# A change to a kernel

A Trainium2 kernel in raw Bass. Each change is traced through the code before it is run; then its result is given, and at the end why.

## The inputs

From the reference program:

~~~python
kernel_name = 'mk_adaln_d1_jaxref_r8_700f6c'
~~~

The reference program's inputs, by name, type and shape:

~~~text
L0_attn_hidden_states: float32 [4, 1024, 128]
L0_attn_Wqkv: float32 [384, 128]
L0_attn_bqkv: float32 [384]
L0_attn_Wd: float32 [128, 128]
L0_attn_bd: float32 [128]
L0_ffn_Wq: float32 [512, 128]
L0_ffn_keys: float32 [4, 128, 2, 64]
L0_ffn_down_embed: float32 [2048, 128]
L0_ffn_up_embed: float32 [2048, 128]
L0_ffn_Wg: float32 [512, 128]
L0_ffn_Wu: float32 [512, 128]
L0_ffn_Wd: float32 [128, 512]
L0_c: float32 [4, 128]
L0_wmod: float32 [128, 768]
~~~

## The kernel

This version passes the check below. Parts that the changes do not touch are left out, as marked.

~~~python
import concourse.bass as bass
from concourse import mybir
from contextlib import ExitStack
F32 = mybir.dt.float32
BF16 = mybir.dt.bfloat16
U32 = mybir.dt.uint32
ALU = mybir.AluOpType
ACT = mybir.ActivationFunctionType
AX = mybir.AxisListType
B, S, D = 4, 1024, 128
P = 128
NI = S // P
H, HD = 16, 8
G2 = H // 2
SCALE = HD ** -0.5
EPS = 1e-5
INTER, RH, NKEY, NEXP, TOPK = 512, 4, 128, 2048, 8
HALF = 64
NB = 32
NC = P // NB
KR = 48
SLOTS = RH * TOPK + 1
BIG = -1.0e30
C_ID, C_MASK, C_BONES = 0, P, 2 * P
C_COS = C_BONES + H
C_SIN = C_COS + S
C_EYE = C_SIN + S
C_DZ = C_EYE + NB * NB
C_IOTA = C_DZ + HD + 1
C_ALL = C_IOTA + TOPK
# ... lines 31 to 36 left out
    hh, d, g2 = row // 64, row // 8 % 8, row % 8
# ... lines 38 to 46 left out
def adaln_block(nc, x, wqkv, bqkv, wd, bd, wq, keys, down, up, wg, wu, wd2, cc, wmod, cst_in, out, STOP=3, dbg=None):
    ctx = ExitStack()
    with ctx:
        def sb(name, shape, dt=F32, at=ctx):
            return at.enter_context(nc.sbuf_tensor(name, shape, dt))
        def sem(name):
            return ctx.enter_context(nc.semaphore(name))
        def dram(name, shape, dt):
            return nc.dram_tensor(name, shape, dt, kind="Internal").ap()
        qs_d = dram("qs_d", [B, 2, KR, G2, S], BF16)
        ks_d = dram("ks_d", [B, 2, KR, G2, S], BF16)
        ed_d = dram("ed_d", [B, P, 2, G2, P], F32)
        rd_d = dram("rd_d", [B * H, P], F32)
        z_d = dram("z_d", [P, 2, NB, NB], F32)
        table = dram("table", [NEXP, 2 * D], F32)
        cst = sb("cst", [P, C_ALL])
# ... lines 63 to 67 left out
        a_all = sb("a_all", [P, B, NI, H, HD + 1])
        ident = cst[:, C_ID:C_ID + P]
        pb = [ctx.enter_context(nc.psum_tensor(f"pb{i}", [P, 1024], F32)) for i in range(4)]
        names = ("w_in", "tab_in", "c_ready", "wt_ps", "wt_sb", "silu_c", "scb", "mod_ps", "mod_sb", "setup_dve", "pool_c",
# ... lines 72 to 74 left out
                 "ka_free", "qk_ld", "max_lg", "max_red", "mx_ready", "mT_done", "qm_ready", "e_lg", "exp_done",
                 "av_done", "ed_masked", "ast_ready", "r_done", "r_evac", "ed_st", "a_ready",
# ... lines 77 to 82 left out
        def link(eng, ins, own, count):
            count[0] += 1
            ins.then_inc(own, 1)
            eng.wait_ge(own, count[0])
        def wait_alone(eng, what, value, passed):
            eng.wait_ge(s[what], value)
            eng.sem_inc(s[passed], 1)
        att = ExitStack()
        v_all = sb("v_all", [P, B, NI, H, HD], at=att)
        ldg = sb("ldg", [P, B, NI, H], at=att)
        ka = sb("ka", [P, G2, S], BF16, at=att)
        qa = sb("qa", [P, G2, P], BF16, at=att)
        mx = sb("mx", [P, G2, P], BF16, at=att)
        identb = sb("identb", [P, P], BF16, at=att)
        maskb = sb("maskb", [P, P], BF16, at=att)
# ... lines 98 to 121 left out
        qm = sb("qm", [P, G2, P], BF16, at=att)
        mraw = sb("mraw", [P, H, 2], at=att)
        mfin = sb("mfin", [P, H], at=att)
        esub = sb("esub", [P, B, H], at=att)
        es = sb("es", [P, B, H], at=att)
        et = sb("et", [P, 2, 8, P], at=att)
        ed = sb("ed", [P, 2, G2, P], at=att)
        ast = sb("ast", [P, NI - 1, H, HD + 1], at=att)
        rsb = sb("rsb", [P, B, H, HD + 1], at=att)
        rdn = sb("rdn", [P, B, H], at=att)
        rn = sb("rn", [P, B, H, HD], at=att)
        rdT = sb("rdT", [B * H, P], at=att)
        xb = sb("xb", [P, 2, NB, NB], at=att)
        rdb = sb("rdb", [P, 2, NB], at=att)
        zb = sb("zb", [P, 2, NB, NB], at=att)
        tb = sb("tb", [P, 2, NB, NB], at=att)
        edb = sb("edb", [P, 2, G2, P], at=att)
        vtb = sb("vtb", [P, H, NB], at=att)
        rr = sb("rr", [P, H, HD], at=att)
        acur = sb("acur", [P, H, HD], at=att)
# ... lines 142 to 180 left out
        def chunks_before(i):
            return 4 * sum(2 * (j + 1) for j in range(i))
        def chunk(i, b, n):
            return chunks_before(i) + b * (2 * (i + 1)) + n
        def mcount(i):
            return H * (1 if i < 4 else 2)
        def mlg(i, b, n):
            return 4 * sum(mcount(j) for j in range(i)) + b * mcount(i) + n
        def off(i, b, n):
            return 4 * sum(2 * j for j in range(i)) + b * (2 * i) + n
        def blocks(i, n):
            res = []
            for hh in range(2):
                for k in range(4):
                    if n < 2:
                        res.append((hh * 4 + k, 4 * n + k, hh, i))
                    else:
                        m = 4 * (n - 2) + k
                        res.append((hh * 4 + k, m // i, hh, m % i))
            return res
        block = ctx.enter_context(nc.Block())
        NSETUP_IN = [0]
        @block.sync
        def _(sp):
            w = s["w_in"]
            def ld(dst, src):
                sp.dma_start(dst, src).then_inc(w, 16)
                NSETUP_IN[0] += 1
# ... lines 209 to 238 left out
            sp.sem_inc(s["ed_st"], 16)
            for i in range(NI):
                with sp.Fori(0, B) as b:
                    step = 4 * i + b
                    sp.wait_ge(s["ka_free"], step + 1)
                    for hh in range(2):
                        sp.dma_start(ka[64 * hh:64 * hh + KR, :, 0:(i + 1) * P], ks_d[b, hh, :, :, 0:(i + 1) * P]).then_inc(s["qk_ld"], 16)
                        sp.dma_start(qa[64 * hh:64 * hh + KR, :, :], qs_d[b, hh, :, :, i * P:(i + 1) * P]).then_inc(s["qk_ld"], 16)
                    sp.wait_ge(s["ed_masked"], step + 1)
                    sp.dma_start(ed_d[b], ed[:, :, :, :]).then_inc(s["ed_st"], 16)
                sp.wait_ge(s["ed_st"], 64 * (i + 1) + 16)
                sp.wait_ge(s["z_st"], 16 * i) if i else None
                for b in range(B):
# ... lines 252 to 267 left out
                with sp.Fori(0, B) as b:
                    sp.wait_ge(s["a_ready"], 4 * i + b + 1)
                    sp.dma_start(edb[:, :, :, :], ed_d[b]).then_inc(s["vt_ld"], 16)
                    zv = z_d.rearrange("(b c g) e k i -> b c e k g i", b=B, c=NC)
                    vv = vtb[:, :, :].rearrange("p (g e) i -> p e g i", e=2)
                    for c in range(NC):
                        for hh in range(2):
                            sp.dma_start(vv[c * NB:(c + 1) * NB, hh, :, :], zv[b, c, hh, :, :, :]).then_inc(s["vt_ld"], 16)
# ... lines 276 to 286 left out
        def _(g):
            nc.gpsimd.memset(ones1[:, :], 1.0).then_inc(s["c_ready"], 1)
            nc.gpsimd.memset(ka[:, :, :], 1.0).then_inc(s["c_ready"], 1)
# ... lines 290 to 292 left out
            g.wait_ge(s["c_ready"], 5)
# ... lines 294 to 298 left out
            for i in range(NI):
                with g.Fori(0, B) as b:
                    step = 4 * i + b
                    if i:
                        g.wait_ge(s["a_ready"], 4 * i + 1)
                        g.wait_ge(s["r_done"], step)
                        nc.gpsimd.tensor_copy(ast[:, 0:i, :, :], a_all[:, b, 0:i, :, :]).then_inc(s["ast_ready"], 1)
# ... lines 306 to 326 left out
        def _(a):
# ... lines 328 to 343 left out
            a.sem_inc(s["exp_done"], 2)
            for i in range(NI):
                with a.Fori(0, B) as b:
                    step = 4 * i + b
                    for n in range(2 * (i + 1)):
                        a.wait_ge(s["e_lg"], chunk(i, b, n) + 1)
                        src = pb[1 + n % 2][:, :].rearrange("p (e k i) -> p e k i", e=2, k=4)
                        if n < 2:
                            if n == 0:
                                a.wait_ge(s["ed_st"], 16 * (step + 1))
                            dst = ed[:, :, 4 * n:4 * n + 4, :]
                        else:
                            a.wait_ge(s["av_done"], off(i, b, n - 2) + 1)
                            dst = et[:, n % 2, :, :].rearrange("p (e k) i -> p e k i", e=2)
                        nc.scalar.activation(dst, src, ACT.Exp, scale=SCALE).then_inc(s["exp_done"], 1)
                a.wait_ge(s["mx_ready"], 4 * (i + 1))
                nc.scalar.activation(es[:, :, :], esub[:, :, :], ACT.Exp, scale=SCALE).then_inc(s["es_ready"], 1)
            if STOP < 3:
# ... lines 362 to 383 left out
        def _(pe):
# ... lines 385 to 399 left out
            pe.wait_ge(s["c_ready"], 5)
# ... lines 401 to 427 left out
            pe.sem_inc(s["av_done"], 2)
            pe.sem_inc(s["ka_free"], 1)
            if STOP < 2:
                return
            rp = pb[3][:, 0:H * (HD + 1)].rearrange("p (h d) -> p h d", h=H)
            px = pb[3][:, 512:640].rearrange("p (h d) -> p h d", h=H)
            pacc = pb[3][:, 640:768].rearrange("p (h d) -> p h d", h=H)
            for i in range(NI):
                with pe.Fori(0, B) as b:
                    step = 4 * i + b
                    pe.wait_ge(s["qk_ld"], 64 * (step + 1))
                    n = 0
                    for h in range(H):
                        g2, hh = h // 2, h % 2
                        for c0 in range(0, (i + 1) * P, 512):
                            c1 = min(c0 + 512, (i + 1) * P)
                            bank = pb[0][:, (n % 2) * 512:(n % 2) * 512 + 512]
                            if n >= 2:
                                pe.wait_ge(s["max_red"], mlg(i, b, n - 1))
                            last = mm(bank[:, 0:c1 - c0], qa[64 * hh:64 * hh + KR, g2, :], ka[64 * hh:64 * hh + KR, g2, c0:c1],
                                      start=True, stop=c1 < (i + 1) * P)
                            if c1 == (i + 1) * P:
                                last = mm(bank[:, i * P - c0:i * P - c0 + P], identb[:, :], maskb[:, :], start=False, stop=True)
                            last.then_inc(s["max_lg"], 1)
                            n += 1
                    pe.wait_ge(s["mx_ready"], step + 1)
                    for g2 in range(G2):
                        last = mm(pb[0][:, g2 * P:(g2 + 1) * P], mx[:, g2, :], identb[:, :], start=True, stop=True)
                    last.then_inc(s["mT_done"], 1)
                    pe.wait_ge(s["qm_ready"], step + 1)
                    if i:
                        pe.wait_ge(s["ast_ready"], 4 * (i - 1) + b + 1)
                        pe.wait_ge(s["r_evac"], step)
                    started = [False]
                    def multiply(n):
                        if n >= 2:
                            pe.wait_ge(s["exp_done"], chunk(i, b, n) + 3)
                        else:
                            pe.wait_ge(s["ed_masked"], step + 1)
                        for k, g2, hh, j in blocks(i, n):
                            h = 2 * g2 + hh
                            lhs = et[:, n % 2, k, :] if n >= 2 else ed[:, hh, g2, :]
                            rhs = ast[:, j, h, :] if n >= 2 else cst[:, C_DZ:C_DZ + HD + 1]
                            last = mm(rp[:, h, :], lhs, rhs, start=not started[0], stop=True, skip_group_check=True)
                            started[0] = True
                        return last
                    total = 2 * (i + 1)
                    for n in range(total):
                        pe.wait_ge(s["exp_done"], chunk(i, b, n) + 1)
                        for k, g2, hh, j in blocks(i, n):
                            last = mm(pb[1 + n % 2][:, k * P:(k + 1) * P], ka[64 * hh:64 * hh + KR + 2, g2, j * P:(j + 1) * P],
                                      qm[64 * hh:64 * hh + KR + 2, g2, :], start=True, stop=True)
                        last.then_inc(s["e_lg"], 1)
                        if n >= 3:
                            multiply(n - 1).then_inc(s["av_done"], 1)
                    if total > 2:
                        multiply(total - 1).then_inc(s["av_done"], 1)
                    multiply(0)
                    multiply(1).then_inc(s["r_done"], 1)
                    pe.wait_ge(s["r_done"], step + 1)
                    pe.sem_inc(s["ka_free"], 1)
                pe.wait_ge(s["rd_ready"], i + 1)
                mm(pb[0][0:B * H, 0:P], rdn[:, :, :].rearrange("p b h -> p (b h)"), ident, start=True, stop=True).then_inc(s["rdT_ps"], 1)
                with pe.Fori(0, B) as b:
                    step = 4 * i + b
                    pe.wait_ge(s["vt_ld"], 16 * 9 * (step + 1))
                    for c in range(NC):
                        wait_alone(pe, "rr_ready", 4 * step + c + 1, "passed_pe")
                        rows = slice(c * NB, (c + 1) * NB)
                        for h in range(H):
                            last = mm(px[rows, h, :], vtb[rows, h, :], rr[rows, h, :], start=True, stop=True, skip_group_check=True)
                        last.then_inc(s["px_done"], 1)
                        if c < NC - 1:
                            pe.wait_ge(s["acur"], 4 * step + c + 1)
                            for h in range(H):
                                last = mm(pacc[:, h, :], edb[rows, h % 2, h // 2, :], acur[rows, h, :], start=(c == 0 and h == 0), stop=True, skip_group_check=True)
                            last.then_inc(s["acc_done"], 1)
# ... lines 505 to 549 left out
        def _(v):
            V = nc.vector
            n = [0]
            def lk(ins):
                link(v, ins, s["dve"], n)
            def restart():
                v.sem_clear(s["dve"])
                n[0] = 0
            v.wait_ge(s["w_in"], 16 * NSETUP_IN[0])
            v.wait_ge(s["c_ready"], 5)
# ... lines 560 to 630 left out
            rp = pb[3][:, 0:H * (HD + 1)].rearrange("p (h d) -> p h d", h=H)
            px = pb[3][:, 512:640].rearrange("p (h d) -> p h d", h=H)
            pacc = pb[3][:, 640:768].rearrange("p (h d) -> p h d", h=H)
            v.sem_inc(s["a_ready"], 1)
            mrow = mx[:, :, :].rearrange("p g (e c) -> p g e c", e=2)
            for i in range(NI):
                with v.Fori(0, B) as b:
                    step = 4 * i + b
                    restart()
                    k = 0
                    nch = 1 if i < 4 else 2
                    for h in range(H):
                        for c in range(nch):
                            w = min(512, (i + 1) * P - 512 * c)
                            v.wait_ge(s["max_lg"], mlg(i, b, k) + 1)
                            V.reduce_max(mraw[:, h, c:c + 1], pb[0][:, (k % 2) * 512:(k % 2) * 512 + w], AX.X).then_inc(s["max_red"], 1)
                            k += 1
                    v.wait_ge(s["max_red"], mlg(i, b, k))
                    if nch == 2:
                        lk(V.tensor_tensor(mfin[:, :], mraw[:, :, 0], mraw[:, :, 1], ALU.max))
                    else:
                        lk(V.tensor_copy(mfin[:, :], mraw[:, :, 0]))
                    mf = mfin[:, :].rearrange("p (g e) -> p g e", e=2)
                    lk(V.tensor_scalar(mrow[:, :, :, KR], mf, -1.0, None, ALU.mult))
                    lk(V.scalar_tensor_tensor(mrow[:, :, :, KR + 1], mf, -1.0, mrow[:, :, :, KR], ALU.mult, ALU.subtract))
                    eb = esub[:, b, :].rearrange("p (g e) -> p g e", e=2)
                    lb = ldg[:, b, i, :].rearrange("p (g e) -> p g e", e=2)
                    if i:
                        v.wait_ge(s["es_ready"], i)
                    lk(V.tensor_tensor(eb, lb, mrow[:, :, :, KR], ALU.add))
                    V.tensor_tensor(eb, eb, mrow[:, :, :, KR + 1], ALU.add).then_inc(s["mx_ready"], 1)
                    v.wait_ge(s["mT_done"], step + 1)
                    V.tensor_tensor(qm[:, :, :].rearrange("p g n -> p (g n)"), qa[:, :, :].rearrange("p g n -> p (g n)"), pb[0][:, :], ALU.add).then_inc(s["qm_ready"], 1)
                    v.wait_ge(s["r_done"], step + 1)
                    V.tensor_copy(rsb[:, b, :, :], rp).then_inc(s["r_evac"], 1)
# ... lines 666 to 670 left out
                lk(V.tensor_tensor(rn[:, :, :, :], v_all[:, :, i, :, :], es[:, :, :].unsqueeze(3).broadcast_to([P, B, H, HD]), ALU.mult))
                lk(V.tensor_tensor(rn[:, :, :, :], rn[:, :, :, :], rsb[:, :, :, 0:HD], ALU.add))
                lk(V.tensor_tensor(rn[:, :, :, :], rn[:, :, :, :], rdn[:, :, :].unsqueeze(3).broadcast_to([P, B, H, HD]), ALU.mult))
                v.wait_ge(s["rdT_ps"], i + 1)
                V.tensor_copy(rdT[:, :], pb[0][0:B * H, 0:P]).then_inc(s["rdT_sb"], 1)
                v.wait_ge(s["z_st"], 16 * i) if i else None
# ... lines 677 to 680 left out
                for j in range(NB - 1):
                    w, u = NB - 1 - j, j + 1
                    for e in range(2):
                        lk(V.tensor_tensor(tb[:, e, 0:u, 0:w], xb[:, e, j:j + 1, u:].broadcast_to([P, u, w]),
                                           zb[:, e, 0:u, j:j + 1].broadcast_to([P, u, w]), ALU.mult)) if e else \
                            V.tensor_tensor(tb[:, e, 0:u, 0:w], xb[:, e, j:j + 1, u:].broadcast_to([P, u, w]),
                                            zb[:, e, 0:u, j:j + 1].broadcast_to([P, u, w]), ALU.mult)
# ... lines 688 to 692 left out
                with v.Fori(0, B) as b:
                    step = 4 * i + b
                    restart()
                    for c in range(NC):
                        rows = slice(c * NB, (c + 1) * NB)
                        if c == 0:
                            V.tensor_copy(rr[rows, :, :], rn[rows, b, :, :]).then_inc(s["rr_ready"], 1)
                        else:
                            v.wait_ge(s["acc_done"], 3 * step + c)
                            lk(V.tensor_tensor(rr[rows, :, :], pacc[rows, :, :], rdn[rows, b, :].unsqueeze(2).broadcast_to([NB, H, HD]), ALU.mult))
                            V.tensor_tensor(rr[rows, :, :], rr[rows, :, :], rn[rows, b, :, :], ALU.add).then_inc(s["rr_ready"], 1)
                        v.wait_ge(s["px_done"], 4 * step + c + 1)
                        V.tensor_copy(acur[rows, :, :], px[rows, :, :]).then_inc(s["acur"], 1)
                    v.wait_ge(s["acur"], 4 * step + 4)
                    V.tensor_copy(a_all[:, b, i, :, 0:HD], acur[:, :, :]).then_inc(s["a_ready"], 1)
                    v.wait_ge(s["a_ready"], step + 2)
# ... lines 709 to 711 left out
            with v.Fori(0, NI) as i:
# ... lines 713 to 750 left out
                TH = B * RH
# ... lines 752 to 800 left out
def kernel(**inputs):
# ... lines 802 to 809 left out
    args = [nc.dram_tensor(n, a.shape, mybir.dt.from_np(a.dtype), kind="ExternalInput").ap() for n, a in arrays.items()]
    args.append(nc.dram_tensor("out", (B, S, D), F32, kind="ExternalOutput").ap())
# ... lines 812 to 815 left out
~~~

## The check

Each version is built for the chip and then run in the instruction-level simulator with its race detector on. The run must end, and the outputs must be finite and agree with the reference within bounds. A version can fail by a data race, a semaphore race, a deadlock, NaN or inf, wrong values, a read of memory that it has not written, or a refusal by the build. The simulator fills memory that was never written with NaN and refuses most reads of bytes that still belong to an earlier tile. The race detector takes semaphore waits and drains, with what follows from them, as order. Queue order serves between TensorE's matmuls and transposes, except in the row-tile case below; on another engine it does not order a compute instruction's write after an earlier compute instruction's read, whatever the distance. It also counts as data races, when nothing orders them, two engines on one PSUM bank and 32-partition quadrant, reads included; two matmuls from different row tiles of one tiling mode into one bank and quadrant; and two Pool instructions in which different Q7 cores both read or both write the same 16 partitions, the cores being counted from each operand's start partition. A wait on an engine's compute instruction covers its earlier compute instructions. Most reads of SBUF or PSUM bytes last written under another tensor's name are refused, padding included.

## Change 1, to the kernel above

~~~diff
--- before.py
+++ after.py
@@ -72,8 +72,8 @@
                  "bias_ps",
                  "h_ready", "hT_ps", "hT_sb", "var_ready", "sd_ready", "proj", "rope", "parts", "parts_st", "prod_ready",
                  "ld_ps", "ld_sb", "v_ps", "v_sb",
-                 "ka_free", "qk_ld", "max_lg", "max_red", "mx_ready", "mT_done", "qm_ready", "e_lg", "exp_done",
-                 "av_done", "ed_masked", "ast_ready", "r_done", "r_evac", "ed_st", "a_ready",
+                 "m_ld", "e_ld", "e_done", "rT_sb", "rn_ps", "max_lg", "max_red", "mx_ready", "mT_done", "qm_ready", "e_lg", "exp_done",
+                 "av_done", "ed_masked", "ast_ready", "ast2_ready", "r_done", "r_evac", "ed_st", "a_ready",
                  "rd_ready", "rdT_ps", "rdT_sb", "rd_st", "x_ld", "es_ready", "z_ready", "z_st",
                  "vt_ld", "rr_ready", "px_done", "acur", "acc_done",
                  "ac_ready", "at_ps", "at_sb", "y_ps", "h2_ready", "var2", "sd2", "h2T_ps", "h2T_sb", "gu_ps", "sg", "act",
@@ -90,7 +90,8 @@
         att = ExitStack()
         v_all = sb("v_all", [P, B, NI, H, HD], at=att)
         ldg = sb("ldg", [P, B, NI, H], at=att)
-        ka = sb("ka", [P, G2, S], BF16, at=att)
+        km = sb("km", [P, G2, S], BF16, at=att)
+        ke = sb("ke", [P, G2, S], BF16, at=att)
         qa = sb("qa", [P, G2, P], BF16, at=att)
         mx = sb("mx", [P, G2, P], BF16, at=att)
         identb = sb("identb", [P, P], BF16, at=att)
@@ -135,10 +136,11 @@
         rdb = sb("rdb", [P, 2, NB], at=att)
         zb = sb("zb", [P, 2, NB, NB], at=att)
         tb = sb("tb", [P, 2, NB, NB], at=att)
-        edb = sb("edb", [P, 2, G2, P], at=att)
-        vtb = sb("vtb", [P, H, NB], at=att)
-        rr = sb("rr", [P, H, HD], at=att)
-        acur = sb("acur", [P, H, HD], at=att)
+        edb = sb("edb", [P, 2, 2, G2, P], at=att)
+        vtb = sb("vtb", [P, 2, H, NB], at=att)
+        rts = sb("rts", [P, 4, P], at=att)
+        rr = sb("rr", [P, 2, H, HD], at=att)
+        acur = sb("acur", [P, 2, H, HD], at=att)
         att.close()
         ffn = ctx
         gbuf = sb("gbuf", [P, SLOTS, 2 * D], at=ffn)
@@ -190,14 +192,15 @@
             return 4 * sum(2 * j for j in range(i)) + b * (2 * i) + n
         def blocks(i, n):
             res = []
-            for hh in range(2):
-                for k in range(4):
-                    if n < 2:
-                        res.append((hh * 4 + k, 4 * n + k, hh, i))
-                    else:
-                        m = 4 * (n - 2) + k
-                        res.append((hh * 4 + k, m // i, hh, m % i))
+            for k in range(4):
+                for hh in range(2):
+                    g2, j = (4 * n + k, i) if n < 2 else (4 * (n % 2) + k, (n - 2) // 2)
+                    res.append((hh * 4 + k, g2, hh, j))
             return res
+        rT = pb[3][:, 0:512].rearrange("p (g n) -> p g n", g=4)
+        rback = pb[3][:, 512:1024].rearrange("p (g q d) -> p g q d", g=4, q=4)
+        px = [t.rearrange("p (h d) -> p h d", h=H) for t in (pb[3][:, 512:640], pb[1][:, 0:128])]
+        pacc = [t.rearrange("p (h d) -> p h d", h=H) for t in (pb[1][:, 512:640], pb[2][:, 0:128])]
         block = ctx.enter_context(nc.Block())
         NSETUP_IN = [0]
         @block.sync
@@ -237,15 +240,29 @@
                 return
             sp.wait_ge(s["pool_c"], 1)
             sp.sem_inc(s["ed_st"], 16)
+            def load_max(i, b):
+                for hh in range(2):
+                    sp.dma_start(km[64 * hh:64 * hh + KR, :, 0:(i + 1) * P], ks_d[b, hh, :, :, 0:(i + 1) * P]).then_inc(s["m_ld"], 16)
+                    sp.dma_start(qa[64 * hh:64 * hh + KR, :, :], qs_d[b, hh, :, :, i * P:(i + 1) * P]).then_inc(s["m_ld"], 16)
+            def load_exp(i, b):
+                for hh in range(2):
+                    sp.dma_start(ke[64 * hh:64 * hh + KR, :, 0:(i + 1) * P], ks_d[b, hh, :, :, 0:(i + 1) * P]).then_inc(s["e_ld"], 16)
+            def attend_dma(i, b, after):
+                step = 4 * i + b
+                sp.wait_ge(s["qm_ready"], step + 1)
+                if after:
+                    load_max(*after)
+                sp.wait_ge(s["ed_masked"], step + 1)
+                sp.dma_start(ed_d[b], ed[:, :, :, :]).then_inc(s["ed_st"], 16)
+                sp.wait_ge(s["e_done"], step + 1)
+                if after:
+                    load_exp(*after)
+            load_max(0, 0)
+            load_exp(0, 0)
             for i in range(NI):
-                with sp.Fori(0, B) as b:
-                    step = 4 * i + b
-                    sp.wait_ge(s["ka_free"], step + 1)
-                    for hh in range(2):
-                        sp.dma_start(ka[64 * hh:64 * hh + KR, :, 0:(i + 1) * P], ks_d[b, hh, :, :, 0:(i + 1) * P]).then_inc(s["qk_ld"], 16)
-                        sp.dma_start(qa[64 * hh:64 * hh + KR, :, :], qs_d[b, hh, :, :, i * P:(i + 1) * P]).then_inc(s["qk_ld"], 16)
-                    sp.wait_ge(s["ed_masked"], step + 1)
-                    sp.dma_start(ed_d[b], ed[:, :, :, :]).then_inc(s["ed_st"], 16)
+                with sp.Fori(0, B - 1) as b:
+                    attend_dma(i, b, (i, b + 1))
+                attend_dma(i, B - 1, (i + 1, 0) if i < NI - 1 else None)
                 sp.wait_ge(s["ed_st"], 64 * (i + 1) + 16)
                 sp.wait_ge(s["z_st"], 16 * i) if i else None
                 for b in range(B):
@@ -265,14 +282,16 @@
                 sp.wait_ge(s["z_ready"], i + 1)
                 sp.dma_start(z_d, zb[:, :, :, :]).then_inc(s["z_st"], 16)
                 sp.wait_ge(s["z_st"], 16 * (i + 1))
-                with sp.Fori(0, B) as b:
-                    sp.wait_ge(s["a_ready"], 4 * i + b + 1)
-                    sp.dma_start(edb[:, :, :, :], ed_d[b]).then_inc(s["vt_ld"], 16)
-                    zv = z_d.rearrange("(b c g) e k i -> b c e k g i", b=B, c=NC)
-                    vv = vtb[:, :, :].rearrange("p (g e) i -> p e g i", e=2)
-                    for c in range(NC):
-                        for hh in range(2):
-                            sp.dma_start(vv[c * NB:(c + 1) * NB, hh, :, :], zv[b, c, hh, :, :, :]).then_inc(s["vt_ld"], 16)
+                zv = z_d.rearrange("(b c g) e k i -> b c e k g i", b=B, c=NC)
+                with sp.Fori(0, B // 2) as pair:
+                    sp.wait_ge(s["a_ready"], 4 * i + 2 * pair + 1)
+                    for m in range(2):
+                        b = 2 * pair + m
+                        sp.dma_start(edb[:, m, :, :, :], ed_d[b]).then_inc(s["vt_ld"], 16)
+                        vv = vtb[:, m, :, :].rearrange("p (g e) i -> p e g i", e=2)
+                        for c in range(NC):
+                            for hh in range(2):
+                                sp.dma_start(vv[c * NB:(c + 1) * NB, hh, :, :], zv[b, c, hh, :, :, :]).then_inc(s["vt_ld"], 16)
             if STOP < 3:
                 return
             sp.wait_ge(s["tab_in"], 32)
@@ -286,23 +305,28 @@
         @block.gpsimd
         def _(g):
             nc.gpsimd.memset(ones1[:, :], 1.0).then_inc(s["c_ready"], 1)
-            nc.gpsimd.memset(ka[:, :, :], 1.0).then_inc(s["c_ready"], 1)
+            nc.gpsimd.memset(km[:, :, :], 1.0).then_inc(s["c_ready"], 1)
+            nc.gpsimd.memset(ke[:, :, :], 1.0).then_inc(s["c_ready"], 1)
             nc.gpsimd.memset(qa[:, :, :], 0.0).then_inc(s["c_ready"], 1)
             nc.gpsimd.memset(mx[:, :, :], 0.0).then_inc(s["c_ready"], 1)
             nc.gpsimd.memset(a_all[:, :, :, :, :], 1.0).then_inc(s["c_ready"], 1)
-            g.wait_ge(s["c_ready"], 5)
+            g.wait_ge(s["c_ready"], 6)
             g.sem_inc(s["pool_c"], 1)
             zero = g.to_reg(0.0)
             last_gathered = g.to_reg(NEXP - 2)
             if STOP < 2:
                 return
             for i in range(NI):
+                half = (i + 1) // 2
                 with g.Fori(0, B) as b:
                     step = 4 * i + b
                     if i:
                         g.wait_ge(s["a_ready"], 4 * i + 1)
-                        g.wait_ge(s["r_done"], step)
-                        nc.gpsimd.tensor_copy(ast[:, 0:i, :, :], a_all[:, b, 0:i, :, :]).then_inc(s["ast_ready"], 1)
+                        g.wait_ge(s["av_done"], off(i, b, 0) - 2 * (i - half) + 2)
+                        nc.gpsimd.tensor_copy(ast[:, 0:half, :, :], a_all[:, b, 0:half, :, :]).then_inc(s["ast_ready"], 1)
+                        if i > half:
+                            wait_alone(g, "r_done", step, "passed_pool")
+                            nc.gpsimd.tensor_copy(ast[:, half:i, :, :], a_all[:, b, half:i, :, :]).then_inc(s["ast2_ready"], 1)
                     wait_alone(g, "exp_done", chunk(i, b, 1) + 1 + 2, "passed_pool")
                     nc.gpsimd.affine_select(out=ed[:, :, :, :], in_=ed[:, :, :, :], compare_op=ALU.is_ge, fill=zero, base=0,
                                             pattern=[[0, 2], [0, G2], [1, P]], channel_multiplier=-1).then_inc(s["ed_masked"], 1)
@@ -342,22 +366,36 @@
             if STOP < 2:
                 return
             a.sem_inc(s["exp_done"], 2)
+            def exps(i, b):
+                step = 4 * i + b
+                for n in range(2 * (i + 1)):
+                    a.wait_ge(s["e_lg"], chunk(i, b, n) + 1)
+                    src = pb[1 + n % 2][:, :].rearrange("p (e k i) -> p e k i", e=2, k=4)
+                    if n < 2:
+                        if n == 0:
+                            a.wait_ge(s["ed_st"], 16 * (step + 1))
+                        dst = ed[:, :, 4 * n:4 * n + 4, :]
+                    else:
+                        a.wait_ge(s["av_done"], off(i, b, n - 2) + 1)
+                        dst = et[:, n % 2, :, :].rearrange("p (e k) i -> p e k i", e=2)
+                    nc.scalar.activation(dst, src, ACT.Exp, scale=SCALE).then_inc(s["exp_done"], 1)
+                a.wait_ge(s["r_done"], step + 1)
+                nc.scalar.activation(rts[:, :, :].rearrange("p g n -> p (g n)"), pb[3][:, 0:512], ACT.Copy).then_inc(s["rT_sb"], 1)
             for i in range(NI):
-                with a.Fori(0, B) as b:
-                    step = 4 * i + b
-                    for n in range(2 * (i + 1)):
-                        a.wait_ge(s["e_lg"], chunk(i, b, n) + 1)
-                        src = pb[1 + n % 2][:, :].rearrange("p (e k i) -> p e k i", e=2, k=4)
-                        if n < 2:
-                            if n == 0:
-                                a.wait_ge(s["ed_st"], 16 * (step + 1))
-                            dst = ed[:, :, 4 * n:4 * n + 4, :]
-                        else:
-                            a.wait_ge(s["av_done"], off(i, b, n - 2) + 1)
-                            dst = et[:, n % 2, :, :].rearrange("p (e k) i -> p e k i", e=2)
-                        nc.scalar.activation(dst, src, ACT.Exp, scale=SCALE).then_inc(s["exp_done"], 1)
+                with a.Fori(0, B - 1) as b:
+                    exps(i, b)
                 a.wait_ge(s["mx_ready"], 4 * (i + 1))
                 nc.scalar.activation(es[:, :, :], esub[:, :, :], ACT.Exp, scale=SCALE).then_inc(s["es_ready"], 1)
+                exps(i, B - 1)
+                with a.Fori(0, B // 2) as pair:
+                    for c in range(NC):
+                        rows = slice(c * NB, (c + 1) * NB)
+                        for m in range(2):
+                            n = 8 * (2 * i + pair) + 2 * c + m
+                            a.wait_ge(s["px_done"], n + 1)
+                            if c == 0:
+                                a.wait_ge(s["a_ready"], 4 * i + 2 * pair + 1)
+                            nc.scalar.activation(acur[rows, m, :, :], px[m][rows, :, :], ACT.Copy).then_inc(s["acur"], 1)
             if STOP < 3:
                 return
             with a.Fori(0, NI) as i:
@@ -397,7 +435,7 @@
                     pe.wait_ge(s["mod_sb"], b)
                 mm(pb[0][:, 0:512], scb[:, b, :], wm[:, 0:512], start=True, stop=True)
                 mm(pb[0][:, 512:768], scb[:, b, :], wm[:, 512:768], start=True, stop=True).then_inc(s["mod_ps"], 1)
-            pe.wait_ge(s["c_ready"], 5)
+            pe.wait_ge(s["c_ready"], 6)
             pe.wait_ge(s["setup_dve"], 1)
             for n in range(4):
                 last = mm(pb[3][:, n:n + 1], brow[0:1, n, :], ones1[0:1, 0:1], start=True, stop=True)
@@ -426,82 +464,111 @@
                 pe.wait_ge(s["v_sb"], b + 1)
                 pe.wait_ge(s["ld_sb"], b + 1)
             pe.sem_inc(s["av_done"], 2)
-            pe.sem_inc(s["ka_free"], 1)
             if STOP < 2:
                 return
-            rp = pb[3][:, 0:H * (HD + 1)].rearrange("p (h d) -> p h d", h=H)
-            px = pb[3][:, 512:640].rearrange("p (h d) -> p h d", h=H)
-            pacc = pb[3][:, 640:768].rearrange("p (h d) -> p h d", h=H)
+            def max_units(i, b):
+                n = 0
+                for h in range(H):
+                    g2, hh = h // 2, h % 2
+                    for c0 in range(0, (i + 1) * P, 512):
+                        c1 = min(c0 + 512, (i + 1) * P)
+                        if n == 0:
+                            pe.wait_ge(s["m_ld"], 64 * (4 * i + b + 1))
+                        bank = pb[0][:, (n % 2) * 512:(n % 2) * 512 + 512]
+                        if n >= 2:
+                            pe.wait_ge(s["max_red"], mlg(i, b, n - 1))
+                        last = mm(bank[:, 0:c1 - c0], qa[64 * hh:64 * hh + KR, g2, :], km[64 * hh:64 * hh + KR, g2, c0:c1],
+                                  start=True, stop=c1 < (i + 1) * P)
+                        if c1 == (i + 1) * P:
+                            last = mm(bank[:, i * P - c0:i * P - c0 + P], identb[:, :], maskb[:, :], start=False, stop=True)
+                        last.then_inc(s["max_lg"], 1)
+                        n += 1
+                        yield
+            def turn_maxima(i, b):
+                pe.wait_ge(s["mx_ready"], 4 * i + b + 1)
+                for g2 in range(G2):
+                    last = mm(pb[0][:, g2 * P:(g2 + 1) * P], mx[:, g2, :], identb[:, :], start=True, stop=True)
+                last.then_inc(s["mT_done"], 1)
+            def attend(i, b, after):
+                step = 4 * i + b
+                total = 2 * (i + 1)
+                half = (i + 1) // 2
+                units = max_units(*after) if after else iter(())
+                share = -(-mcount(after[0]) // total) if after else 0
+                started = set()
+                def multiply(n):
+                    if n >= 2:
+                        pe.wait_ge(s["exp_done"], chunk(i, b, n) + 3)
+                        if n == 2:
+                            pe.wait_ge(s["ast_ready"], 4 * (i - 1) + b + 1)
+                        if n == 2 + 2 * half:
+                            pe.wait_ge(s["ast2_ready"], 4 * (i - 2) + b + 1)
+                    elif n == 0:
+                        pe.wait_ge(s["ed_masked"], step + 1)
+                    for k, g2, hh, j in blocks(i, n):
+                        h = 2 * g2 + hh
+                        q = h % 4
+                        rhs = et[:, n % 2, k, :] if n >= 2 else ed[:, hh, g2, :]
+                        lhs = ast[:, j, h, :] if n >= 2 else cst[:, C_DZ:C_DZ + HD + 1]
+                        last = mm(rT[32 * q:32 * q + HD + 1, h // 4, :], lhs, rhs, start=q not in started, stop=True, skip_group_check=True)
+                        started.add(q)
+                    return last
+                pe.wait_ge(s["e_ld"], 32 * (step + 1))
+                pe.wait_ge(s["qm_ready"], step + 1)
+                for n in range(total):
+                    pe.wait_ge(s["exp_done"], chunk(i, b, n) + 1)
+                    for k, g2, hh, j in blocks(i, n):
+                        last = mm(pb[1 + n % 2][:, k * P:(k + 1) * P], ke[64 * hh:64 * hh + KR + 2, g2, j * P:(j + 1) * P],
+                                  qm[64 * hh:64 * hh + KR + 2, g2, :], start=True, stop=True)
+                    last.then_inc(s["e_lg"], 1)
+                    if n == total - 1:
+                        pe.wait_ge(s["e_lg"], chunk(i, b, n) + 1)
+                        pe.sem_inc(s["e_done"], 1)
+                    for _ in range(share):
+                        next(units, None)
+                    if n >= 3:
+                        multiply(n - 1).then_inc(s["av_done"], 1)
+                for _ in units:
+                    pass
+                if total > 2:
+                    multiply(total - 1).then_inc(s["av_done"], 1)
+                multiply(0)
+                last = multiply(1)
+                last.then_inc(s["r_done"], 1)
+                if after:
+                    turn_maxima(*after)
+                pe.wait_ge(s["rT_sb"], step + 1)
+                for g4 in range(4):
+                    last = mm(pb[3][:, 512 + g4 * P:512 + (g4 + 1) * P], rts[:, g4, :], ident, start=True, stop=True)
+                last.then_inc(s["rn_ps"], 1)
+            for _ in max_units(0, 0):
+                pass
+            turn_maxima(0, 0)
             for i in range(NI):
-                with pe.Fori(0, B) as b:
-                    step = 4 * i + b
-                    pe.wait_ge(s["qk_ld"], 64 * (step + 1))
-                    n = 0
-                    for h in range(H):
-                        g2, hh = h // 2, h % 2
-                        for c0 in range(0, (i + 1) * P, 512):
-                            c1 = min(c0 + 512, (i + 1) * P)
-                            bank = pb[0][:, (n % 2) * 512:(n % 2) * 512 + 512]
-                            if n >= 2:
-                                pe.wait_ge(s["max_red"], mlg(i, b, n - 1))
-                            last = mm(bank[:, 0:c1 - c0], qa[64 * hh:64 * hh + KR, g2, :], ka[64 * hh:64 * hh + KR, g2, c0:c1],
-                                      start=True, stop=c1 < (i + 1) * P)
-                            if c1 == (i + 1) * P:
-                                last = mm(bank[:, i * P - c0:i * P - c0 + P], identb[:, :], maskb[:, :], start=False, stop=True)
-                            last.then_inc(s["max_lg"], 1)
-                            n += 1
-                    pe.wait_ge(s["mx_ready"], step + 1)
-                    for g2 in range(G2):
-                        last = mm(pb[0][:, g2 * P:(g2 + 1) * P], mx[:, g2, :], identb[:, :], start=True, stop=True)
-                    last.then_inc(s["mT_done"], 1)
-                    pe.wait_ge(s["qm_ready"], step + 1)
-                    if i:
-                        pe.wait_ge(s["ast_ready"], 4 * (i - 1) + b + 1)
-                        pe.wait_ge(s["r_evac"], step)
-                    started = [False]
-                    def multiply(n):
-                        if n >= 2:
-                            pe.wait_ge(s["exp_done"], chunk(i, b, n) + 3)
-                        else:
-                            pe.wait_ge(s["ed_masked"], step + 1)
-                        for k, g2, hh, j in blocks(i, n):
-                            h = 2 * g2 + hh
-                            lhs = et[:, n % 2, k, :] if n >= 2 else ed[:, hh, g2, :]
-                            rhs = ast[:, j, h, :] if n >= 2 else cst[:, C_DZ:C_DZ + HD + 1]
-                            last = mm(rp[:, h, :], lhs, rhs, start=not started[0], stop=True, skip_group_check=True)
-                            started[0] = True
-                        return last
-                    total = 2 * (i + 1)
-                    for n in range(total):
-                        pe.wait_ge(s["exp_done"], chunk(i, b, n) + 1)
-                        for k, g2, hh, j in blocks(i, n):
-                            last = mm(pb[1 + n % 2][:, k * P:(k + 1) * P], ka[64 * hh:64 * hh + KR + 2, g2, j * P:(j + 1) * P],
-                                      qm[64 * hh:64 * hh + KR + 2, g2, :], start=True, stop=True)
-                        last.then_inc(s["e_lg"], 1)
-                        if n >= 3:
-                            multiply(n - 1).then_inc(s["av_done"], 1)
-                    if total > 2:
-                        multiply(total - 1).then_inc(s["av_done"], 1)
-                    multiply(0)
-                    multiply(1).then_inc(s["r_done"], 1)
-                    pe.wait_ge(s["r_done"], step + 1)
-                    pe.sem_inc(s["ka_free"], 1)
+                with pe.Fori(0, B - 1) as b:
+                    attend(i, b, (i, b + 1))
+                attend(i, B - 1, (i + 1, 0) if i < NI - 1 else None)
                 pe.wait_ge(s["rd_ready"], i + 1)
-                mm(pb[0][0:B * H, 0:P], rdn[:, :, :].rearrange("p b h -> p (b h)"), ident, start=True, stop=True).then_inc(s["rdT_ps"], 1)
-                with pe.Fori(0, B) as b:
-                    step = 4 * i + b
-                    pe.wait_ge(s["vt_ld"], 16 * 9 * (step + 1))
+                mm(pb[1][0:B * H, 0:P], rdn[:, :, :].rearrange("p b h -> p (b h)"), ident, start=True, stop=True).then_inc(s["rdT_ps"], 1)
+                with pe.Fori(0, B // 2) as pair:
+                    two = 2 * i + pair
+                    pe.wait_ge(s["vt_ld"], 2 * 16 * 9 * (two + 1))
                     for c in range(NC):
-                        wait_alone(pe, "rr_ready", 4 * step + c + 1, "passed_pe")
                         rows = slice(c * NB, (c + 1) * NB)
-                        for h in range(H):
-                            last = mm(px[rows, h, :], vtb[rows, h, :], rr[rows, h, :], start=True, stop=True, skip_group_check=True)
-                        last.then_inc(s["px_done"], 1)
+                        for m in range(2):
+                            wait_alone(pe, "rr_ready", 8 * two + 2 * c + m + 1, "passed_pe")
+                            for h in range(H):
+                                last = mm(px[m][rows, h, :], vtb[rows, m, h, :], rr[rows, m, h, :], start=True, stop=True, skip_group_check=True)
+                            last.then_inc(s["px_done"], 1)
                         if c < NC - 1:
-                            pe.wait_ge(s["acur"], 4 * step + c + 1)
-                            for h in range(H):
-                                last = mm(pacc[:, h, :], edb[rows, h % 2, h // 2, :], acur[rows, h, :], start=(c == 0 and h == 0), stop=True, skip_group_check=True)
-                            last.then_inc(s["acc_done"], 1)
+                            for m in range(2):
+                                wait_alone(pe, "acur", 8 * two + 2 * c + m + 1, "passed_pe")
+                                for h in range(H):
+                                    for to in range(c + 1, NC):
+                                        last = mm(pacc[m][to * NB:(to + 1) * NB, h, :], edb[rows, m, h % 2, h // 2, to * NB:(to + 1) * NB],
+                                                  acur[rows, m, h, :], start=(c == 0 and h == 0), stop=True, skip_group_check=True)
+                                last.then_inc(s["acc_done"], 1)
+                pe.wait_ge(s["acur"], 16 * (i + 1))
             if STOP < 3:
                 return
             pe.sem_inc(s["at_ps"], 1)
@@ -556,7 +623,7 @@
                 v.sem_clear(s["dve"])
                 n[0] = 0
             v.wait_ge(s["w_in"], 16 * NSETUP_IN[0])
-            v.wait_ge(s["c_ready"], 5)
+            v.wait_ge(s["c_ready"], 6)
             V.tensor_copy(identb[:, :], ident)
             lk(V.tensor_copy(maskb[:, :], cst[:, C_MASK:C_MASK + P]))
             v.wait_ge(s["wt_sb"], 1)
@@ -628,84 +695,91 @@
                 v.wait_ge(s["parts_st"], 16 * 24 * (b + 1))
             if STOP < 2:
                 return
-            rp = pb[3][:, 0:H * (HD + 1)].rearrange("p (h d) -> p h d", h=H)
-            px = pb[3][:, 512:640].rearrange("p (h d) -> p h d", h=H)
-            pacc = pb[3][:, 640:768].rearrange("p (h d) -> p h d", h=H)
             v.sem_inc(s["a_ready"], 1)
             mrow = mx[:, :, :].rearrange("p g (e c) -> p g e c", e=2)
+            restart()
+            v.wait_ge(s["ld_sb"], B)
+            lk(V.memset(pb[3][:, 0:512], 0.0))
+            def maxima(i, b):
+                k = 0
+                nch = 1 if i < 4 else 2
+                for h in range(H):
+                    for c in range(nch):
+                        w = min(512, (i + 1) * P - 512 * c)
+                        v.wait_ge(s["max_lg"], mlg(i, b, k) + 1)
+                        V.reduce_max(mraw[:, h, c:c + 1], pb[0][:, (k % 2) * 512:(k % 2) * 512 + w], AX.X).then_inc(s["max_red"], 1)
+                        k += 1
+                v.wait_ge(s["max_red"], mlg(i, b, k))
+                if nch == 2:
+                    lk(V.tensor_tensor(mfin[:, :], mraw[:, :, 0], mraw[:, :, 1], ALU.max))
+                else:
+                    lk(V.tensor_copy(mfin[:, :], mraw[:, :, 0]))
+                mf = mfin[:, :].rearrange("p (g e) -> p g e", e=2)
+                lk(V.tensor_scalar(mrow[:, :, :, KR], mf, -1.0, None, ALU.mult))
+                lk(V.scalar_tensor_tensor(mrow[:, :, :, KR + 1], mf, -1.0, mrow[:, :, :, KR], ALU.mult, ALU.subtract))
+                eb = esub[:, b, :].rearrange("p (g e) -> p g e", e=2)
+                lb = ldg[:, b, i, :].rearrange("p (g e) -> p g e", e=2)
+                if i:
+                    v.wait_ge(s["es_ready"], i)
+                lk(V.tensor_tensor(eb, lb, mrow[:, :, :, KR], ALU.add))
+                V.tensor_tensor(eb, eb, mrow[:, :, :, KR + 1], ALU.add).then_inc(s["mx_ready"], 1)
+            def shifted_queries(i, b):
+                v.wait_ge(s["mT_done"], 4 * i + b + 1)
+                V.tensor_tensor(qm[:, :, :].rearrange("p g n -> p (g n)"), qa[:, :, :].rearrange("p g n -> p (g n)"), pb[0][:, :], ALU.add).then_inc(s["qm_ready"], 1)
+            def attend_dve(i, b, after):
+                restart()
+                if after:
+                    maxima(*after)
+                    shifted_queries(*after)
+                v.wait_ge(s["rn_ps"], 4 * i + b + 1)
+                V.tensor_copy(rsb[:, b, :, :].rearrange("p (g q) d -> p g q d", g=4), rback[:, :, :, 0:HD + 1]).then_inc(s["r_evac"], 1)
+            maxima(0, 0)
+            shifted_queries(0, 0)
             for i in range(NI):
-                with v.Fori(0, B) as b:
-                    step = 4 * i + b
-                    restart()
-                    k = 0
-                    nch = 1 if i < 4 else 2
-                    for h in range(H):
-                        for c in range(nch):
-                            w = min(512, (i + 1) * P - 512 * c)
-                            v.wait_ge(s["max_lg"], mlg(i, b, k) + 1)
-                            V.reduce_max(mraw[:, h, c:c + 1], pb[0][:, (k % 2) * 512:(k % 2) * 512 + w], AX.X).then_inc(s["max_red"], 1)
-                            k += 1
-                    v.wait_ge(s["max_red"], mlg(i, b, k))
-                    if nch == 2:
-                        lk(V.tensor_tensor(mfin[:, :], mraw[:, :, 0], mraw[:, :, 1], ALU.max))
-                    else:
-                        lk(V.tensor_copy(mfin[:, :], mraw[:, :, 0]))
-                    mf = mfin[:, :].rearrange("p (g e) -> p g e", e=2)
-                    lk(V.tensor_scalar(mrow[:, :, :, KR], mf, -1.0, None, ALU.mult))
-                    lk(V.scalar_tensor_tensor(mrow[:, :, :, KR + 1], mf, -1.0, mrow[:, :, :, KR], ALU.mult, ALU.subtract))
-                    eb = esub[:, b, :].rearrange("p (g e) -> p g e", e=2)
-                    lb = ldg[:, b, i, :].rearrange("p (g e) -> p g e", e=2)
-                    if i:
-                        v.wait_ge(s["es_ready"], i)
-                    lk(V.tensor_tensor(eb, lb, mrow[:, :, :, KR], ALU.add))
-                    V.tensor_tensor(eb, eb, mrow[:, :, :, KR + 1], ALU.add).then_inc(s["mx_ready"], 1)
-                    v.wait_ge(s["mT_done"], step + 1)
-                    V.tensor_tensor(qm[:, :, :].rearrange("p g n -> p (g n)"), qa[:, :, :].rearrange("p g n -> p (g n)"), pb[0][:, :], ALU.add).then_inc(s["qm_ready"], 1)
-                    v.wait_ge(s["r_done"], step + 1)
-                    V.tensor_copy(rsb[:, b, :, :], rp).then_inc(s["r_evac"], 1)
+                with v.Fori(0, B - 1) as b:
+                    attend_dve(i, b, (i, b + 1))
+                attend_dve(i, B - 1, (i + 1, 0) if i < NI - 1 else None)
                 restart()
                 v.wait_ge(s["r_evac"], 4 * (i + 1))
                 V.reciprocal(rdn[:, :, :], rsb[:, :, :, HD]).then_inc(s["rd_ready"], 1)
                 v.wait_ge(s["es_ready"], i + 1)
                 v.wait_ge(s["rd_ready"], i + 1)
+                v.wait_ge(s["rdT_ps"], i + 1)
+                V.tensor_copy(rdT[:, :], pb[1][0:B * H, 0:P]).then_inc(s["rdT_sb"], 1)
                 lk(V.tensor_tensor(rn[:, :, :, :], v_all[:, :, i, :, :], es[:, :, :].unsqueeze(3).broadcast_to([P, B, H, HD]), ALU.mult))
                 lk(V.tensor_tensor(rn[:, :, :, :], rn[:, :, :, :], rsb[:, :, :, 0:HD], ALU.add))
                 lk(V.tensor_tensor(rn[:, :, :, :], rn[:, :, :, :], rdn[:, :, :].unsqueeze(3).broadcast_to([P, B, H, HD]), ALU.mult))
-                v.wait_ge(s["rdT_ps"], i + 1)
-                V.tensor_copy(rdT[:, :], pb[0][0:B * H, 0:P]).then_inc(s["rdT_sb"], 1)
-                v.wait_ge(s["z_st"], 16 * i) if i else None
+                if i:
+                    v.wait_ge(s["z_st"], 16 * i)
                 for e in range(2):
                     lk(V.tensor_copy(zb[:, e, :, :].rearrange("p k i -> p (k i)"), cst[:, C_EYE:C_EYE + NB * NB]))
                 v.wait_ge(s["x_ld"], 16 * 64 * (i + 1))
                 lk(V.tensor_tensor(xb[:, :, :, :], xb[:, :, :, :], rdb[:, :, :].unsqueeze(2).broadcast_to([P, 2, NB, NB]), ALU.mult))
                 for j in range(NB - 1):
                     w, u = NB - 1 - j, j + 1
-                    for e in range(2):
-                        lk(V.tensor_tensor(tb[:, e, 0:u, 0:w], xb[:, e, j:j + 1, u:].broadcast_to([P, u, w]),
-                                           zb[:, e, 0:u, j:j + 1].broadcast_to([P, u, w]), ALU.mult)) if e else \
-                            V.tensor_tensor(tb[:, e, 0:u, 0:w], xb[:, e, j:j + 1, u:].broadcast_to([P, u, w]),
-                                            zb[:, e, 0:u, j:j + 1].broadcast_to([P, u, w]), ALU.mult)
+                    lk(V.tensor_tensor(tb[:, :, 0:u, 0:w], xb[:, :, j:j + 1, u:].broadcast_to([P, 2, u, w]),
+                                       zb[:, :, 0:u, j:j + 1].broadcast_to([P, 2, u, w]), ALU.mult))
                     ins = V.tensor_tensor(zb[:, :, 0:u, u:], zb[:, :, 0:u, u:], tb[:, :, 0:u, 0:w], ALU.add)
                     if j < NB - 2:
                         lk(ins)
                     else:
                         ins.then_inc(s["z_ready"], 1)
-                with v.Fori(0, B) as b:
-                    step = 4 * i + b
+                with v.Fori(0, B // 2) as pair:
+                    two = 2 * i + pair
                     restart()
                     for c in range(NC):
                         rows = slice(c * NB, (c + 1) * NB)
-                        if c == 0:
-                            V.tensor_copy(rr[rows, :, :], rn[rows, b, :, :]).then_inc(s["rr_ready"], 1)
-                        else:
-                            v.wait_ge(s["acc_done"], 3 * step + c)
-                            lk(V.tensor_tensor(rr[rows, :, :], pacc[rows, :, :], rdn[rows, b, :].unsqueeze(2).broadcast_to([NB, H, HD]), ALU.mult))
-                            V.tensor_tensor(rr[rows, :, :], rr[rows, :, :], rn[rows, b, :, :], ALU.add).then_inc(s["rr_ready"], 1)
-                        v.wait_ge(s["px_done"], 4 * step + c + 1)
-                        V.tensor_copy(acur[rows, :, :], px[rows, :, :]).then_inc(s["acur"], 1)
-                    v.wait_ge(s["acur"], 4 * step + 4)
-                    V.tensor_copy(a_all[:, b, i, :, 0:HD], acur[:, :, :]).then_inc(s["a_ready"], 1)
-                    v.wait_ge(s["a_ready"], step + 2)
+                        for m in range(2):
+                            b = 2 * pair + m
+                            if c == 0:
+                                V.tensor_copy(rr[rows, m, :, :], rn[rows, b, :, :]).then_inc(s["rr_ready"], 1)
+                            else:
+                                v.wait_ge(s["acc_done"], 6 * two + 2 * (c - 1) + m + 1)
+                                lk(V.tensor_tensor(rr[rows, m, :, :], pacc[m][rows, :, :], rdn[rows, b, :].unsqueeze(2).broadcast_to([NB, H, HD]), ALU.mult))
+                                V.tensor_tensor(rr[rows, m, :, :], rr[rows, m, :, :], rn[rows, b, :, :], ALU.add).then_inc(s["rr_ready"], 1)
+                    for m in range(2):
+                        v.wait_ge(s["acur"], 8 * two + 7 + m)
+                        V.tensor_copy(a_all[:, 2 * pair + m, i, :, 0:HD], acur[:, m, :, :]).then_inc(s["a_ready"], 1)
             if STOP < 3:
                 return
             v.sem_inc(s["g_free"], 1)
~~~

### Trace

1. Hunks in order.
 - Semaphores: `ka_free`, `qk_ld` go; `m_ld`, `e_ld`, `e_done`, `rT_sb`, `rn_ps`, `ast2_ready` come.
 - SBUF: `ka` splits into `km` and `ke`; `edb`, `vtb`, `rr`, `acur` double; `rts` is new.
 - `blocks` is reordered. PSUM views: `rT` = pb[3] bank 0, `rback` = pb[3] bank 1, `px` = pb[3] bank 1 and pb[1] bank 0, `pacc` = pb[1] bank 1 and pb[2] bank 0.
 - SP: maxima loads run one step ahead, exp loads follow `e_done`, and `edb`/`vtb` load per pair.
 - Pool: six `c_ready`, and the `ast` copy in two halves.
 - ACT: copies `rT` to `rts`, and `px` to `acur`.
 - PE: `attend` interleaves the next step's maxima; transposed result; paired solve; rdT in pb[1].
 - DVE: memset of `rT`, `maxima`, `shifted_queries`, `attend_dve`, merged `tb` product, paired solve.

2. Loads. `load_max(after)` waits `qm_ready >= step+1`; that add reads `qa` and follows all max matmuls on `km`, `qa`. Each load adds 4*16 = 64, matching `64 * (4*i+b+1)`: step 0 waits 64, step 31 waits 2048. `ke` adds 32 per step and is reloaded after `e_done`, which PE raises only after `e_lg` reaches the final chunk. Both buffers are memset to 1.0 first, so rows KR and KR+1 hold ones.

3. Could the new order deadlock? DVE `maxima(i+1,0)` waits `es_ready >= i+1`. ACT produces it after `mx_ready >= 4*(i+1)`, raised in `attend_dve(i,2)`, and before `exps(i,3)`. For `es_ready` ACT needs nothing from the later maxima. PE needs `max_red`, DVE needs `max_lg`, and units alternate two ahead. The pair loop goes `rr_ready`, `px_done`, `acur`, `acc_done`, with no cycle.

4. Row tiles. Exp blocks put hh=0 into columns 0:512 and hh=1 into 512:1024, so the two row tiles use different banks. For max units with i >= 4 both row tiles reach one bank, but `max_red >= mlg(i,b,n-1)` means unit n-2 was reduced. `pacc` accumulates from row tile c into quadrants `to > c`; c=1 follows `rr_ready`, which follows `acc_done` for c=0.

5. Accumulation flags. `rT` starts once per quadrant q through `started`; the Trainium skill's PSUM page says `first_mm` clears a whole bank on the written quadrants, so later heads in that quadrant find clear bits and overwrite, then add. `pacc` has h=0 starting in each of quadrants 1..3 at c=0. Both are consistent.

6. Is unwritten PSUM read? ACT copies all 128 partitions of `rT`, of which 9 per quadrant are written. `V.memset(pb[3][:, 0:512], 0.0)` precedes `qm_ready`, hence the first multiply, and nothing else in the attention part writes that bank. The identity product maps partition 32q+d to column 32q+d of block g, agreeing with `rback` and head 4g+q.

7. Paired solve. `px[0]` quadrant c is written by PE and read by ACT after `px_done` counts 8*two+2c+m+1. The next pair's PE write follows `rr_ready`, whose DVE instruction follows `acur >= 8*two+7+m`. ACT overwrites `acur` at c=0 only after `a_ready >= 4i+2*pair+1`, which covers both previous `a_all` copies. Before the next attention phase PE waits `acur >= 16*(i+1)`. No gap appears here.

8. Pool `ast`. At i=7, half=4: the first copy waits `off - 6 + 2`, so the previous step's n-2 < 8, meaning j < 4, is finished. The second half waits `r_done`. At b=0 the `a_ready` wait covers the i change.

9. `rts` and `rT`. ACT overwrites `rts` after `r_done >= step+1`; PE read the older `rts` earlier in program order, and its matmuls complete in order. PE rewrites `rT` in the next step after having waited `rT_sb` for this one. Closed.

10. `rback`. The removed block included `pe.wait_ge(s["r_evac"], step)`. Now PE writes pb[3] bank 1 after `rT_sb >= step+1`, and DVE reads it with `V.tensor_copy(rsb..., rback...)` after `rn_ps >= step+1`. What orders the DVE read of step t before the PE write of step t+1? In an ordinary step, `attend` runs `turn_maxima(*after)` before the write: `mx_ready >= t+3` comes from `maxima` for step t+2, which DVE issues in `attend_dve` of t+1, after the `rsb` copy of t. For t=0: DVE copies rsb(0), runs maxima(2), raises `mx_ready` to 3; PE waits 3 before writing `rback` for step 1. Closed. At an i boundary, (3,3) carries after=(4,0), so the same chain holds.

11. The final step is `attend(7, 3, None)`, step 31. `if after:` skips `turn_maxima`, and `units` is empty, so no `mx_ready` or `max_red` wait remains. The remaining PE waits, apart from the one on its own `e_lg`, are:
 - `e_ld >= 1024`: SP, issued after `e_done >= 31`, from PE.
 - `qm_ready >= 32`: DVE raised it in `attend_dve(7,2)`, inside `shifted_queries`, before `v.wait_ge(s["rn_ps"], 31)` and the rsb copy.
 - `exp_done`: ACT, which waits `e_lg`, `ed_st`, `av_done`, and `mx_ready >= 32` for `es`; that too precedes the copy.
 - `ast_ready`, `ast2_ready`, `ed_masked`: Pool, which waits `a_ready >= 29` (DVE in the i=6 solve), `av_done`, `r_done`, `exp_done`.
 - `rT_sb >= 32`: ACT after `r_done`.
 
 None follows the DVE copy of step 30.

12. Could SP carry the order? For step 31 it waits `qm_ready >= 32`, `ed_masked`, `e_done`; none depends on `r_evac` 31. `r_evac` itself is waited only by DVE, at `4*(i+1)`. So the DVE read of `rback` (step 30, bank 1 of pb[3], all quadrants) and PE's four matmuls into that bank (step 31) have no path between them. The elapsed time is long, but between two engines the detector takes only waits and drains, with what follows from them, as order. The PSUM page also warns that engines on one bank and quadrant need a semaphore.

13. Remaining places. The merged `tb` product has three free dims, matching the existing `zb` add. `rdT` uses pb[1] after every exp was waited on; DVE copies it before `rr_ready`. Space grows by about 29 KiB per partition; no total can be formed from the printed lines (partly left out: constants, kernel).

14. Forecast: the values should come out right and no cycle is seen. The fault that exists on every schedule is the unordered `rback` pair at step 31, where the dropped `r_evac` wait has no substitute. A data race is expected.

Verdict before the run: it fails with a data race (chance of passing: 10 in 100).

### Result

The version failed with a data race.

~~~text
PsumBankConflict: PSUM bank conflict (core 0): PE WRITE(pb3) and the earlier DVE READ(pb3) both use PSUM bank 7, partitions 0-31, and nothing orders them: the earlier instruction is DVE instruction #1930 and engine PE is only synchronized with DVE instructions through #1929.
Prior Instruction I-15780 : DVE TensorCopy out=[dt.float32@rsb_set:R[DVE_tmp_15785][[576, 128], [1, 144]]] in=[dt.float32@pb3_set+512:[[1024, 128], [32, 16], [1, 9]]]  update:S[r_evac]++1
Current Instruction I-11186 :  PE Matmult wait:S[rT_sb]>=32 out=[dt.float32@pb3_set+512:[[1024, 128], [1, 128]]] in=[dt.float32@cst_set:[[3361, 128], [1, 128]], dt.float32@rts_set:[[512, 128], [1, 128]]] start_tensor_calc=True stop_tensor_calc=True tile_size=(128, 128) tile_position=(0, 0) 
~~~

## Trying a fix

Step 11, with steps 10 and 12, found this: DVE #1930 is the rsb copy of step 30, and PE's Matmult waiting `rT_sb` >= 32 is step 31's first write into bank 7; `attend(7, 3, None)` skips the `mx_ready` wait. The removed `r_evac` wait must return. A dropped `a_ready` wait is also put back, before `g_free`.

~~~diff
--- before.py
+++ after.py
@@ -538,4 +538,5 @@
                 if after:
                     turn_maxima(*after)
+                pe.wait_ge(s["r_evac"], step)
                 pe.wait_ge(s["rT_sb"], step + 1)
                 for g4 in range(4):
@@ -783,4 +784,5 @@
             if STOP < 3:
                 return
+            v.wait_ge(s["a_ready"], 4 * NI + 1)
             v.sem_inc(s["g_free"], 1)
             with v.Fori(0, NI) as i:
~~~

At step 31 PE waits `r_evac` >= 31, which counts the copy of step 30. That copy needs only `rn_ps` >= 31 from PE's earlier work, so no cycle arises, and step 0 waits for zero. `a_ready` ends at 1 + 32 = 33, which `4 * NI + 1` meets. No space is added. The last solve and the part after attention had not run when the race was reported; a fault in left-out lines there is the main risk. Chance of passing: 82 in 100.

The patched version passed the check.

The pass confirms the `r_evac` wait, which cures the fault; the patched version was not run on a chip. It binds at step 31, where PE's work up to `rT_sb` may still overlap the copy. The `a_ready` wait is added order that no run tested alone, and its need rests on a guess at left-out lines. "needs only `rn_ps` >= 31" is false: in `attend_dve(7, 2)` the copy also follows waits on `max_lg`, `es_ready` and `mT_done`. DVE passes those waits before it raises `qm_ready` to 32, for which PE waits early in step 31, so it stays true that no cycle arises.

## Why change 1 failed

The deciding rule, from the check, is that two engines on one PSUM bank and quadrant need an order made of waits or drains, reads included. Before the change, from i = 1 on, `pe.wait_ge(s["r_evac"], step)` ordered the result's bank, beside the waits on `mx_ready` and `qm_ready`, which DVE then raised only after the previous step's copy. The Trainium skill's PSUM page says that such an overlap raises PSUM_COLLISION and can spoil reads. Whether the two meet on a chip was not tested; PE's write comes only after the products of step 31 and ACT's copy of `rT`, so a meeting is likely rare.

The trace in hindsight. The forecast was right, by the right cause. Steps 11 and 12 decided it: step 11 listed the waits left to PE in `attend(7, 3, None)`, and step 12 found that "none depends on `r_evac` 31". Step 10 had shown why the other steps are safe, through `mx_ready >= t+3`.

Recounted: `m_ld` at 64 per step gives 2048, `e_ld` at 32 per step gives 1024, `a_ready` 29 is 4*7+1, and 14 minus 6 leaves 8 products for the first `ast` half at i=7.

The patched version's pass bears out, for the simulator only, what steps 3 to 9 concluded on deadlock, row tiles, flags, the memset of `rT` and the halved `ast` copy. Step 13 could form no space total from the printed lines; the build accepted the version.

To carry over. When a removed block held a wait that freed a PSUM bank and the new loop takes its order from work for the next step, trace the last step, where that work is skipped, and list each wait left to the writing engine.
